# A change to a kernel

A Trainium2 kernel in raw Bass. Each change is traced through the code before it is run; then its result is given, and at the end why.

## The inputs

From the reference program:

~~~python
kernel_name = 'mk_pixart_resid_d2_seqx_r4_0a0f34'
~~~

The reference program's inputs, by name, type and shape:

~~~text
x: float32 [8, 256, 256]
ctx_1024: float32 [8, 120, 256]
condB_tau: float32 [8]
fside_BxS2_0: float32 [8, 120]
L0_xcond_Wq: float32 [256, 256]
L0_xcond_bq: float32 [256]
L0_xcond_Wk: float32 [256, 256]
L0_xcond_bk: float32 [256]
L0_xcond_Wv: float32 [256, 256]
L0_xcond_bv: float32 [256]
L0_xcond_Wo: float32 [256, 256]
L0_xcond_bo: float32 [256]
L0_ffn_ln1_g: float32 [256]
L0_ffn_ln1_b: float32 [256]
L0_ffn_ln2_g: float32 [256]
L0_ffn_ln2_b: float32 [256]
L0_ffn_wq: float32 [256, 256]
L0_ffn_bq: float32 [256]
L0_ffn_wk: float32 [256, 256]
L0_ffn_bk: float32 [256]
L0_ffn_wv: float32 [256, 256]
L0_ffn_bv: float32 [256]
L0_ffn_wo: float32 [256, 256]
L0_ffn_bo: float32 [256]
L0_ffn_gate_w: float32 [256, 8]
L0_ffn_gate_b: float32 [8]
L0_ffn_w1: float32 [8, 256, 1024]
L0_ffn_b1: float32 [8, 1024]
L0_ffn_w2: float32 [8, 1024, 256]
L0_ffn_b2: float32 [8, 256]
L1_xcond_Wq: float32 [256, 256]
L1_xcond_bq: float32 [256]
L1_xcond_Wk: float32 [256, 256]
L1_xcond_bk: float32 [256]
L1_xcond_Wv: float32 [256, 256]
L1_xcond_bv: float32 [256]
L1_xcond_Wo: float32 [256, 256]
L1_xcond_bo: float32 [256]
L1_ffn_Wc: float32 [256, 32, 4]
L1_ffn_bc: float32 [32, 4]
L1_ffn_W1: float32 [32, 4, 256, 32]
L1_ffn_b1: float32 [32, 4, 32]
L1_ffn_W2: float32 [32, 4, 256, 32]
L1_ffn_b2: float32 [32, 4, 256]
~~~

## The kernel

This version passes the check below. Parts that the changes do not touch are left out, as marked.

~~~python
from contextlib import ExitStack
import concourse.bass as bass
from concourse import mybir
from concourse.alu_op_type import AluOpType as ALU
F32 = mybir.dt.float32
BF = mybir.dt.bfloat16
I32 = mybir.dt.int32
U32 = mybir.dt.uint32
ACT = mybir.ActivationFunctionType
AX = mybir.AxisListType
NT = 16
NB = 8
CK = 120
NTILE = 23
EPS = 1e-5
QP = (0, 0, 0, 1, 1, 2)
# ... lines 17 to 25 stand in the diff
    def put(self, fn, waits=(), signal=True):
        token = None
        if self.chained and self.n:
            waits = (*waits, (self.sem, self.n))
        if signal:
            self.n += 1
            token = (self.sem, self.n)
        self.items.append((tuple(w for w in waits if w is not None), fn, self.sem if signal else None))
        return token
    def dma(self, fn, sem, waits=()):
        self.items.append((tuple(w for w in waits if w is not None), fn, (sem,)))
class Dmas:
    def __init__(self, sems):
        self.sems, self.count, self.at = sems, [0] * len(sems), -1
    def group(self, queue, items, waits=()):
        self.at = (self.at + 1) % len(self.sems)
        i = self.at
        before = (self.sems[i], self.count[i]) if self.count[i] else None
        for fn in items:
            queue.dma(fn, self.sems[i], (*waits, before))
            self.count[i] += 16
        return (self.sems[i], self.count[i])
class Ring:
    def __init__(self, bufs):
        self.bufs, self.free, self.at = bufs, [() for _ in bufs], -1
    def take(self):
        self.at = (self.at + 1) % len(self.bufs)
        return self.at, self.bufs[self.at], self.free[self.at]
def program(nc, D, out, stage):
    with ExitStack() as ctx:
        build(nc, D, out, stage, ctx)
# ... lines 57 to 62 stand in the diff
    def size(shape, dt):
        n = 2 if dt == BF else 4
        for s in shape[1:]:
            n *= s
        return (n + 63) // 64 * 64
    class Area:
        def __init__(self, start, end=nc.sbuf_usable_end):
            self.p, self.end = start, end
        def new(self, name, shape, dt=F32):
            t = at(name, shape, dt, self.p)
            self.p += size(shape, dt)
            assert self.p <= self.end, (name, self.p, self.end)
            return t
    def sem(name):
        return ctx.enter_context(nc.semaphore(name))
    pe, act, dve, pool, sp = (Queue(sem(f"s_{n}"), n == "pool") for n in ("pe", "act", "dve", "pool", "sp"))
    dq = Dmas([sem(f"d_q{i}") for i in range(8)])
    dm = Dmas([sem(f"d_m{i}") for i in range(4)])
    do = Dmas([sem(f"d_o{i}") for i in range(4)])
    dw = Dmas([sem(f"d_w{i}") for i in range(16)])
    dz = Dmas([sem(f"d_z{i}") for i in range(3)])
    dy = Dmas([sem(f"d_y{i}") for i in range(3)])
    ds = Dmas([sem("d_s")])
    dg = Dmas([sem(f"d_g{i}") for i in range(16)])
# ... lines 87 to 92 stand in the diff
    vec = g0.new("vec", [128, 160])
    cst = g0.new("cst", [128, 271])
    mhalf = g0.new("mhalf", [128, 16])
    ST = Ring([(g0.new(f"st{i}", [128, 2, 6]), g0.new(f"mv{i}", [128, 2, 2]), g0.new(f"ve{i}", [128, 2]),
                g0.new(f"rs{i}", [128, 2])) for i in range(3)])
# ... lines 98 to 104 stand in the diff
    V_BQ, V_BK = (0, 4, 8), (2, 6, 10)
    V_G1, V_B1, V_G2, V_B2 = 12, 14, 16, 18
    V_TAU, V_BC, V_BM1, V_BF1, V_GB = 20, 28, 29, 61, 125
    C_DESC, C_K128, C_LT, C_J, C_TIE, C_TRI = 0, 8, 24, 152, 175, 207
    def vcol(i):
        return vec[:, i:i + 1]
    def over(ap, n, d):
        return ap.unsqueeze(d).broadcast_to([*ap.shape[:d], n, *ap.shape[d:]])
    M = Ring(MB)
    S = Ring(PS)
    ufree = [()]
    x_ready = [None] * NT
    y_ready = [None] * NT
    def norm(srcs, dsts, waits, dst_waits=()):
        n = len(srcs)
        k, (st, mv, ve, rs), free = ST.take()
        for i, s in enumerate(srcs):
            t = dve.put(lambda e, i=i, s=s: e.bn_stats(st[:, i, :], s), [*waits, *free])
        for i in range(n):
            t = dve.put(lambda e, i=i: e.bn_aggr(mv[:, i, :], st[:, i, :]), [t])
        t = dve.put(lambda e: e.tensor_scalar(ve[:, 0:n], mv[:, 0:n, 1], EPS, None, ALU.add), [t])
        t = pool.put(lambda e: e.tensor_tensor(rs[:, 0:n], ve[:, 0:n], mhalf[:, 0:n], ALU.pow), [t, t_mh])
        yield
        for i in range(n):
            t = dve.put(lambda e, i=i: e.tensor_scalar(dsts[i], srcs[i], mv[:, i, 0:1], rs[:, i:i + 1],
                                                       ALU.subtract, ALU.mult), [t, *dst_waits])
        ST.free[k] = (t,)
        return t
    def finish(g):
        try:
            while True:
                next(g)
        except StopIteration as e:
            return e.value
    def transposed(src, waits, dst, dst_waits, scale=None, bias=None):
        i, bank, free = M.take()
        for tt in range(2):
            for k in range(2):
                tp = pe.put(lambda e, tt=tt, k=k: e.transpose(
                    bank[:, 256 * k + 128 * tt:256 * k + 128 * tt + 128], src[:, tt, 128 * k:128 * k + 128], idf[:, :]),
                    [*waits, t_idf, *free])
        if scale is None:
            t = act.put(lambda e: e.activation(dst[:, :, :], bank[:, :].rearrange("p (k n) -> p k n", k=2),
                                               ACT.Identity), [tp, *dst_waits])
        else:
            for k in range(2):
                t = act.put(lambda e, k=k: e.activation(dst[:, k, :], bank[:, 256 * k:256 * k + 256], ACT.Identity,
                                                        bias=vcol(bias + k), scale=vcol(scale + k)),
                            [tp, t_vec, *dst_waits])
        M.free[i] = (t,)
# ... lines 155 to 180 stand in the diff
            self.O = Ring([(s.new(f"O{tag}_{i}", [128, 2, 256]), s.new(f"L{tag}_{i}", [64, 64])) for i in range(2)])
            self.nm = Ring([s.new(f"nm{tag}_{i}", [128, 16]) for i in range(2)])
# ... lines 183 to 214 stand in the diff
            self.done, self.outs, self.zero_rows = {}, {}, set()
# ... lines 216 to 222 stand in the diff
            bi, b3, bfree = self.sp3.take()
            th = evac(b3[:, 0, :, 0:n], [*waits, *bfree])
            t0 = evac(tq[:, :, 0:n], [*waits, *tfree])
            tb = pool.put(lambda e: e.tensor_tensor(rq[:, :, 0:n], tq[:, :, 0:n], b3[:, 0, :, 0:n], ALU.subtract),
# ... lines 227 to 229 left out
            td = pool.put(lambda e: e.tensor_tensor(b3[:, 2, :, 0:n], rq[:, :, 0:n], b3[:, 1, :, 0:n], ALU.subtract),
# ... lines 231 to 234 left out
        def stack(self, dst, n, bi, b3, parts, waits):
            g = dq.group(sp, [lambda e, i=i, p=p: e.dma_start(dst[16 * i:16 * i + 16, :, 0:n], b3[:, p, :, 0:n])
                              for i, p in enumerate(parts)], waits)
            self.sp3.free[bi] = (g,)
            return g
        def proj(self, L, b, n):
# ... lines 241 to 262 left out
            def send(what, dst, cols, parts):
                bi, b3, ts = split[what]
                sent[what] = self.stack(dst, cols, bi, b3, parts, [*ts, *ends])
            if L.cross:
                kr.append(dq.group(sp, [lambda e: e.dma_start(
                    self.Ks[slot][96:99, :, 0:CK], over(self.dsx[:, b, :], 16, 1))], [self.t_dsx, *ends]))
# ... lines 269 to 275 stand in the diff
                i, bank, free = M.take()
                for half in range(2):
                    for k in range(2):
# ... lines 279 to 417 left out
        def project(self, L, b, n):
# ... lines 419 to 438 left out
            two, rdy = L.res[:, 2 * b:2 * b + 2, :], (x_ready if L.cross else y_ready)
            t = dve.put(lambda e, bank=bank: e.tensor_tensor(
                two, two, bank[:, :].rearrange("p (t d) -> p t d", t=2), ALU.add), [tp, rdy[2 * b]])
# ... lines 442 to 449 stand in the diff
            for g, times in (
# ... lines 451 to 458 stand in the diff
                g, times, done = task
                while done <= len(times) and now >= (times[done] if done < len(times) else times[-1]):
                    done = done + 1 if next(g, g) is not g else 10 ** 6
                    if done == len(times):
# ... lines 463 to 469 stand in the diff
            main = A.heads(L, n)
            for u in range(UN):
# ... lines 472 to 484 stand in the diff
        two = slice(2 * b, 2 * b + 2)
        r = pool.put(lambda e: e.tensor_tensor(x[:, two, :], x[:, two, :], y[:, two, :], ALU.add),
                     [x_ready[2 * b], y_ready[2 * b]])
# ... lines 488 to 492 left out
        hi, h, hfree = hT.take()
        _, ta = transposed(y[:, two, :], [t], h, hfree, V_G2, V_B2)
        yield
        i, bank, free = M.take()
        for tt in range(2):
# ... lines 498 to 501 left out
        hT.free[hi] = (tl,)
        t = dve.put(lambda e: e.tensor_tensor(oh[:, two, :], bank[:, 0:16].rearrange("p (t e) -> p t e", e=8),
                                              over(vec[:, V_GB:V_GB + 8], 2, 1), ALU.add), [tl, t_vec])
# ... lines 505 to 517 stand in the diff
        oneb = area.new("oneb", [128, 128], BF)
        cmp_ = area.new("cmp", [128, 8, 16])
        nt = area.new("nt", [128, 8])
        tri = area.new("tri", [128, 8, 8])
# ... lines 522 to 537 stand in the diff
        def v(fn, *w):
            return dve.put(fn, w)
        lg = oh
# ... lines 541 to 547 left out
        i, bank, free = M.take()
        tp = pe.put(lambda e: e.matmul(bank[:, 0:136], ltb[:, :], ohb[:, :, :], start=True, stop=False),
                    [t_oh, t_lt, *free])
# ... lines 551 to 563 left out
        M.free[i] = (t,)
# ... lines 565 to 572 left out
        def slots(t_):
            return bass.IndirectOffsetOnAxis(ap=pos[:, t_:t_ + 1].bitcast(U32), axis=0)
        t_sc = ds.group(pool, [lambda e, n=n: e.indirect_dma_start(zb, slots(n), y[:, n, :], None)
                               for n in range(NT)], [t_pos, t_zero, *(y_ready[n] for n in range(NT))])
        zin, up_, ups = {}, {}, {}
        def fetch(j):
# ... lines 579 to 585 stand in the diff
                tp = pe.put(lambda e, k=k: e.transpose(bank[:, 128 * k:128 * k + 128], b[:, 128 * k:128 * k + 128],
                                                       idf[:, :]), [g, *free])
            zt.free[i] = (tp,)
            if j + 3 < NTILE:
                fetch(j + 3)
            zi, zz, zfree = zT.take()
            for k in range(2):
# ... lines 593 to 598 stand in the diff
                for k in range(2):
# ... lines 600 to 613 stand in the diff
            load(dve, ("d", j), te[0:1, j:j + 1], [t_te], 7)
            outs = []
            for g in range(2):
# ... lines 617 to 621 left out
                for k in range(4):
                    f = 4 * g + k
                    if g == 0:
                        to = act.put(lambda e, f=f, k=k, bank=bank: e.activation(
                            md[:, f, :], bank[:, 128 * k:128 * k + 128], ACT.Relu,
                            bias=vec[:, bass.ds(vals["a", j] * 8 + (V_BF1 + f), 1)]), [tp, *dfr])
                    else:
                        to = dve.put(lambda e, f=f, k=k, bank=bank: e.tensor_scalar(
                            md[:, f, :], bank[:, 128 * k:128 * k + 128],
                            vec[:, bass.ds(vals["d", j] * 8 + (V_BF1 + f), 1)], 0.0, ALU.add, ALU.max), [tp, *dfr])
# ... lines 632 to 640 stand in the diff
                        [tp, t_b2, *yfr])
            ufree[0] = (t,)
            g = dy.group(sp, [lambda e: e.dma_start(yb[128 * j:128 * j + 128, :], yo[:, :])], [t])
            yt.free[yi] = (g,)
            ydone[j] = g
# ... lines 646 to 759 stand in the diff
                    s = 4 * (8 * b + q) + j
                    for k in range(2):
# ... lines 762 to 778 stand in the diff
                for k in range(2):
                    tp = pe.put(lambda e, q=q, k=k, bank=bank: e.matmul(
# ... lines 781 to 783 left out
                src = bank[:, :].rearrange("p (k s n) -> p k s n", k=2, s=4)
                if q % 2:
                    t = dve.put(lambda e, s=s, src=src: e.tensor_copy(G[:, :, s:s + 4, :], src), [tp])
                else:
                    t = act.put(lambda e, s=s, src=src: e.activation(G[:, :, s:s + 4, :], src, ACT.Identity), [tp])
# ... lines 789 to 800 stand in the diff
                    tp = pe.put(lambda e, n=n, k=k: e.transpose(
                        bank[:, 256 * n + 128 * k:256 * n + 128 * k + 128], G[:, k, :, 2 * m + n], idf[:, :]),
                        [*Yt[-2:], *free])
            yi, yb_, yfr = Yn.take()
            t = dve.put(lambda e: e.tensor_tensor(yb_[:, :, :], bank[:, :].rearrange("p (n d) -> p n d", n=2),
                                                  over(c2[:, :], 2, 1), ALU.add), [tp, t_c2, *yfr])
            M.free[i] = (t,)
            yn[m] = (yi, yb_, t)
        state = {}
        def combine(m):
# ... lines 811 to 821 left out
            if half:
                t = dve.put(lambda e: e.tensor_tensor(x[:, tile, :], x[:, tile, :], ps[:, 0:256], ALU.add), [tp])
# ... lines 824 to 864 stand in the diff
        dx.group(sp, [lambda e: e.dma_start(ov, src[:, :, :])], [*x_ready, *y_ready])
    for s, c in zip(dx.sems, dx.count):
        if c:
            sp.items.append((((s, c),), None, None))
    def run(q, eng):
        seen = {}
        for waits, fn, sm in q.items:
            for s, v in waits:
# ... lines 873 to 889 left out
def _layouts(i):
    import numpy as np
    f = np.float32
    A = {}
# ... lines 894 to 902 left out
    def rows(w):
        return w.reshape(2, 2, 4, 16, 256).transpose(2, 3, 1, 0, 4).reshape(128, -1)
# ... lines 905 to 918 left out
    vec = []
# ... lines 920 to 926 left out
    sel = np.zeros((2, 4, 2, 4, 4, 16, 2), f)
    for h in range(2):
        for j in range(4):
# ... lines 930 to 937 stand in the diff
            S[:, :, h, q, h, q, :] = sel[h, :, :, q].reshape(4, 2, 128)
    A["sel"] = np.ascontiguousarray(S.reshape(64, 2, 4, 128))
# ... lines 940 to 960 left out
    A = _layouts(i)
    arrays = {f"in_{k}": v for k, v in A.items()}
    D = {k: nc.dram_tensor(f"in_{k}", v.shape, mybir.dt.from_np(v.dtype), kind="ExternalInput").ap()
         for k, v in A.items()}
# ... lines 965 to 968 left out
~~~

## The check

Each version is built for the chip and then run in the instruction-level simulator with its race detector on. The run must end, and the outputs must be finite and agree with the reference within bounds. A version can fail by a data race, a semaphore race, a deadlock, NaN or inf, wrong values, a read of memory that it has not written, or a refusal by the build. The simulator fills memory that was never written with NaN and refuses most reads of bytes that still belong to an earlier tile. The race detector takes semaphore waits and drains, with what follows from them, as order. Queue order serves between TensorE's matmuls and transposes, except in the row-tile case below; on another engine it does not order a compute instruction's write after an earlier compute instruction's read, whatever the distance. It also counts as data races, when nothing orders them, two engines on one PSUM bank and 32-partition quadrant, reads included; two matmuls from different row tiles of one tiling mode into one bank and quadrant; and two Pool instructions in which different Q7 cores both read or both write the same 16 partitions, the cores being counted from each operand's start partition. A wait on an engine's compute instruction covers its earlier compute instructions. Most reads of SBUF or PSUM bytes last written under another tensor's name are refused, padding included.

## Change 1, to the kernel above

~~~diff
--- before.py
+++ after.py
@@ -17,9 +17,12 @@
 KP = (0, 1, 2, 0, 1, 0)
 T_CROSS = (-3.7, -3.4, -2.95, -2.75, -2.5, -2.25)
 T_SELF = (-4.0, -3.8, -3.6, -3.3, -2.95, -2.75, -2.5, -2.25)
+EARLY = (0, 0.1, 0.9)
 T_MAX = (-1.75, -0.55)
 T_PROJECT = (1.4, 1.65, 1.9)
 T_AFTER = (2.1, 2.35, 2.6, 2.85)
+T_FRONT = (2.1, 2.35, 2.6, 2.85, 3.1, 3.35)
+T_BEFORE = (-4.8, -3.95)
 class Queue:
     def __init__(self, sem, chained=False):
         self.sem, self.n, self.items, self.chained = sem, 0, [], chained
@@ -57,6 +60,7 @@
 def build(nc, D, out, stage, ctx):
     zb = nc.dram_tensor("zb", (NTILE * 128, 256), F32, kind="Internal").ap()
     yb = nc.dram_tensor("yb", (NTILE * 128, 256), F32, kind="Internal").ap()
+    ones = D["ones"].bitcast(BF)
     base = [nc.sbuf_base + (-nc.sbuf_base) % 64]
     def at(name, shape, dt, off):
         return nc.alloc_sbuf_tensor_at(name, shape, dt, offset=off)
@@ -87,6 +91,7 @@
     dx = Dmas([sem(f"d_x{i}") for i in range(4)])
     g0 = Area(base[0])
     x = g0.new("x", [128, NT, 256])
+    y_at = g0.p
     y = g0.new("y", [128, NT, 256])
     idf = g0.new("idf", [128, 128])
     idb = g0.new("idb", [128, 128], BF)
@@ -98,7 +103,7 @@
     oh = g0.new("oh", [128, NT, 8])
     gw = g0.new("gw", [128, 2, 8])
     hT = Ring([g0.new(f"ghT{i}", [128, 2, 256]) for i in range(2)])
-    nxt = g0.p
+    pos = g0.new("pos", [128, NT], I32)
     PS = [nc.alloc_psum_tensor(f"PS{i}", [128, 1024], F32) for i in range(2)]
     U = nc.alloc_psum_tensor("U", [128, 512], F32)
     MB = [nc.alloc_psum_tensor(f"MB{i}", [128, 512], F32) for i in range(3)]
@@ -155,26 +160,26 @@
         return tp, t
     t_vec = dw.group(sp, [lambda e: e.dma_start(vec[:, 0:133], D["vec"])])
     xv = D["x"].rearrange("(t p) d -> p t d", p=128)
-    for i in range(8):
+    def load_x(i):
         x_ready[2 * i] = x_ready[2 * i + 1] = dw.group(
-            act, [lambda e, i=i: e.dma_start(x[:, 2 * i:2 * i + 2, :], xv[:, 2 * i:2 * i + 2, :])])
+            sp, [lambda e: e.dma_start(x[:, 2 * i:2 * i + 2, :], xv[:, 2 * i:2 * i + 2, :])])
+    load_x(0)
     t_idf = dw.group(sp, [lambda e: e.dma_start(idf[:, :], D["idf"])])
     t_mh = pool.put(lambda e: e.memset(mhalf[:, :], -0.5))
     t_idb = dve.put(lambda e: e.tensor_copy(idb[:, :], idf[:, :]), [t_idf])
     class Layer:
-        def __init__(self, n, W):
+        def __init__(self, n, W, waits=()):
             self.n, self.cross = n, n != 1
-            self.t_W = dw.group(sp, [lambda e: e.dma_start(W[:, :], D[f"W{n}"])])
+            self.t_W = dw.group(sp, [lambda e: e.dma_start(W[:, :], D[f"W{n}"])], waits)
             self.wq, self.wk, self.wv, self.wo = (
                 W[:, 512 * i:512 * i + 512].rearrange("p (k n) -> p k n", k=2) for i in range(4))
             self.bv, self.bo = W[:, 2048:2304], W[:, 2304:2560]
             self.res = x if self.cross else y
     class Attention:
-        def __init__(self, tag, small, mid_, big, ksw):
-            self.ksw = ksw
-            s, m, g = small, mid_, big
-            self.ctx = s.new(f"ctx{tag}", [128, 2, NB * CK])
-            self.t_ctx = dw.group(sp, [lambda e: e.dma_start(self.ctx[:, :, :], D["ctx"])])
+        def __init__(self, tag, small, region, ksw, waits=()):
+            self.ksw, self.waits = ksw, waits
+            s, m = small(), region()
+            self.ctx = region(131072 - 8192).new(f"ctx{tag}", [128, 2, NB * CK])
             self.tb = s.new(f"tb{tag}", [128, 2, 8])
             self.dsx = s.new(f"dsx{tag}", [3, NB, CK], BF)
             self.Ub = Ring([s.new(f"Ub{tag}_{i}", [128, 2, 2, 256]) for i in range(2)])
@@ -183,32 +188,35 @@
             self.Mh = Ring([s.new(f"Mh{tag}_{i}", [128, 32], BF) for i in range(4)])
             self.mT = Ring([s.new(f"mT{tag}_{i}", [32, 256], BF) for i in range(2)])
             self.sel = s.new(f"sel{tag}", [64, 2, 4, 128])
-            self.t_sel = dw.group(sp, [lambda e: e.dma_start(self.sel[:, :, :, :], D["sel"])])
             self.z = Ring([m.new(f"z{tag}_{i}", [128, 2, 256]) for i in range(2)])
             self.zT = Ring([m.new(f"zT{tag}_{i}", [128, 2, 256]) for i in range(2)])
             self.tq = Ring([m.new(f"tq{tag}_{i}", [128, 2, 256]) for i in range(2)])
             self.rq = Ring([m.new(f"rq{tag}_{i}", [128, 2, 256]) for i in range(2)])
             self.sp3 = Ring([m.new(f"sp{tag}_{i}", [128, 3, 2, 256], BF) for i in range(4)])
-            self.Qs = [g.new(f"Qs{tag}_{i}", [128, 16, 256], BF) for i in range(4)]
-            self.Ks = [g.new(f"Ks{tag}_{i}", [128, 16, ksw], BF) for i in range(4)]
-            self.Va = [g.new(f"Va{tag}_{i}", [128, 2, 16, 32]) for i in range(4)]
-            self.P = Ring([g.new(f"P{tag}_{i}", [128, 1024]) for i in range(3)])
+            stacks = m.new(f"QK{tag}", [128, 4, 4096 + 16 * ksw], BF)
+            self.Qs = [stacks[:, i, 0:4096].rearrange("p (h n) -> p h n", h=16) for i in range(4)]
+            self.Ks = [stacks[:, i, 4096:].rearrange("p (h n) -> p h n", h=16) for i in range(4)]
+            vt = 1 if ksw == CK else 2
+            self.Va = [m.new(f"Va{tag}_{i}", [128, vt, 16, 32]) for i in range(4)]
+            self.P = Ring([m.new(f"P{tag}_{i}", [128, 1024]) for i in range(3)])
+            assert m.p <= m.end - (8192 if vt == 2 else 131072 - 98304)
             dr, dr1 = self.tq.bufs[0][0:8, 0, 0:CK], self.tq.bufs[1][0:8, 0, 0:CK]
             dsp = self.sp3.bufs[0][0:8, :, 0, 0:CK]
+            t = dw.group(sp, [lambda e: e.dma_start(dr, D["delta"])], waits)
+            self.t_ctx = dw.group(sp, [lambda e: e.dma_start(self.ctx[:, :, :], D["ctx"])], waits)
             self.t_ones = [dw.group(sp, [
-                lambda e, i=i: e.dma_start(self.Qs[i][96:99, :, :], D["ones"][0:3, 0:4096]) for i in range(4)] + [
-                lambda e, i=i: e.dma_start(self.Ks[i][99:101, :, :], D["ones"][0:2, 0:16 * ksw]) for i in range(4)])]
+                lambda e: e.dma_start(stacks[96:99, :, 0:4096], ones[0:3, :].rearrange("p (s n) -> p s n", s=4)),
+                lambda e: e.dma_start(stacks[99:101, :, 4096:], ones[0:2, 0:64 * ksw].rearrange(
+                    "p (s n) -> p s n", s=4))], waits)]
             for i in range(4):
-                self.t_va = pool.put(lambda e, i=i: e.memset(self.Va[i][:, :, :, 1:32:2], 1.0))
-            for half in range(2):
-                self.t_tb = None
-            t = dw.group(sp, [lambda e: e.dma_start(dr, D["delta"])])
+                self.t_va = pool.put(lambda e, i=i: e.memset(self.Va[i][:, :, :, 1:32:2], 1.0), waits)
             t = dve.put(lambda e: e.tensor_copy(dsp[:, 0, :], dr), [t])
             t = dve.put(lambda e: e.tensor_tensor(dr1, dr, dsp[:, 0, :], ALU.subtract), [t])
             t = dve.put(lambda e: e.tensor_copy(dsp[:, 1, :], dr1), [t])
             t = dve.put(lambda e: e.tensor_tensor(dsp[:, 2, :], dr1, dsp[:, 1, :], ALU.subtract), [t])
             self.t_dsx = dw.group(sp, [lambda e, i=i: e.dma_start(self.dsx[i:i + 1, :, :], dsp[:, i, :])
                                        for i in range(3)], [t])
+            self.t_sel = dw.group(sp, [lambda e: e.dma_start(self.sel[:, :, :, :], D["sel"])], waits)
             self.tq.free = [(t,), (t,)]
             self.sp3.free[0] = (self.t_dsx,)
             self.q_ready, self.k_ready, self.v_ready, self.m_ready = {}, {}, {}, {}
@@ -216,7 +224,8 @@
         def bias(self, L):
             for half in range(2):
                 self.t_tb = dve.put(lambda e, half=half: e.tensor_scalar(
-                    self.tb[:, half, :], vec[:, V_TAU:V_TAU + 8], vcol(V_BQ[L.n] + half), None, ALU.mult), [t_vec])
+                    self.tb[:, half, :], vec[:, V_TAU:V_TAU + 8], vcol(V_BQ[L.n] + half), None, ALU.mult),
+                    [t_vec, *self.waits])
         def split(self, evac, waits, n):
             ti, tq, tfree = self.tq.take()
             ri, rq, rfree = self.rq.take()
@@ -269,7 +278,7 @@
             elif slot not in self.zero_rows:
                 self.zero_rows.add(slot)
                 kr.append(dq.group(sp, [lambda e: e.dma_start(
-                    self.Ks[slot][96:99, :, :], D["ones"][3:6, 0:16 * self.ksw])], ends))
+                    self.Ks[slot][96:99, :, :], ones[3:6, 0:16 * self.ksw].rearrange("p (h n) -> p h n", h=16))], ends))
             for what, w, vb in (("q", L.wq, V_BQ), ("k", L.wk, V_BK)):
                 ext = L.cross and what == "k"
                 cols = 256 if what == "q" else NK
@@ -442,8 +451,13 @@
             M.free[i] = (t,)
             rdy[2 * b] = rdy[2 * b + 1] = t
             yield
-    def pipeline(work, after):
-        N, tasks = len(work), []
+    def snap():
+        ts = [(q.sem, q.n) for q in (pe, act, dve, pool) if q.n]
+        for d in (dq, dm, do, dz, dy):
+            ts += [(s, c) for s, c in zip(d.sems, d.count) if c]
+        return ts
+    def pipeline(work, after, others):
+        N, tasks = len(work), [[g, times, 0] for g, times in others]
         def even(pieces, first, last):
             return [first + (last - first) * i / pieces for i in range(pieces)]
         for n, (A, L, b) in enumerate(work):
@@ -451,8 +465,9 @@
                     (A.proj(L, b, n), T_CROSS if L.cross else T_SELF),
                     (A.maxima(L, n), even(11 if L.cross else 19, *T_MAX)),
                     (A.project(L, b, n), T_PROJECT),
-                    (after(L, b), T_AFTER)):
-                tasks.append([g, [n + t for t in times], 0])
+                    (after(L, b), T_AFTER if L.n == 1 else T_FRONT)):
+                early = EARLY[n] if n < 3 and times[0] < -2 else n
+                tasks.append([g, [early + t for t in times], 0])
         tasks.sort(key=lambda task: task[1][0])
         def sides(now):
             for task in tasks:
@@ -463,7 +478,7 @@
                         finish(g)
                         done = 10 ** 6
                 task[2] = done
-        for n in range(-40, 0):
+        for n in range(-60, 0):
             sides(n / 10)
         for n, (A, L, b) in enumerate(work):
             UN = 8 if L.cross else 16
@@ -472,13 +487,12 @@
                 next(main)
                 sides(n + (u + 1) / UN)
             next(main, None)
-        for u in range(16):
-            sides(N + u / 4)
+        for u in range(48):
+            sides(N + u / 8)
     vals = {}
     def load(q, key, ap, waits, top):
         q.put(lambda e: vals.__setitem__(key, e.value_load(ap, min_val=0, max_val=top)), waits, signal=False)
     gate_t = [None]
-    t_gw = dw.group(sp, [lambda e: e.dma_start(gw[:, :, :], D["gw"])])
     def gate(L, b):
         if L.n != 1:
             return
@@ -505,13 +519,9 @@
         M.free[i] = (t,)
         gate_t[0] = t
         yield
-    def moe_by_token(area):
-        w1 = area.new("mw1", [128, 8, 2, 1024])
-        w2 = area.new("mw2", [128, 8, 8, 256])
+    def moe_by_token(area, w1, w2, t_w1, t_w2):
         b2 = area.new("mb2", [128, 8, 256])
-        t_b2 = dw.group(sp, [lambda e: e.dma_start(b2[:, :, :], D["b2"])])
-        t_w1 = dw.group(act, [lambda e, k=k: e.dma_start(w1[:, k, :, :], D["mw1"][k]) for k in range(8)])
-        t_w2 = dw.group(act, [lambda e, k=k: e.dma_start(w2[:, k, :, :], D["mw2"][k]) for k in range(8)])
+        t_b2 = dw.group(sp, [lambda e: e.dma_start(b2[:, :, :], D["b2"])], snap())
         mx = area.new("mx", [128, NT])
         ohb = area.new("ohb", [128, NT + 1, 8], BF)
         ltb = area.new("ltb", [128, 128], BF)
@@ -522,16 +532,15 @@
         binc = area.new("binc", [128, 8])
         rk = area.new("rk", [128, NT, 8])
         posf = area.new("posf", [128, NT])
-        pos = area.new("pos", [128, NT], I32)
         tej = area.new("tej", [128, NTILE, 8])
         tef = area.new("tef", [128, NTILE])
         te = area.new("te", [128, NTILE], I32)
         zt = Ring([area.new(f"zt{i}", [128, 256]) for i in range(3)])
         zT = Ring([area.new(f"mzT{i}", [128, 2, 128]) for i in range(2)])
-        mid = Ring([area.new(f"mid{i}", [128, 1024]) for i in range(2)])
-        mdT = Ring([area.new(f"mdT{i}", [128, 8, 128]) for i in range(2)])
+        mid = Ring([area.new(f"mid{i}", [128, 1024]) for i in range(1)])
+        mdT = Ring([area.new(f"mdT{i}", [128, 8, 128]) for i in range(1)])
         yt = Ring([area.new(f"yt{i}", [128, 256]) for i in range(3)])
-        t_lt = pool.put(lambda e: e.tensor_copy(ltb[:, :], cst[:, C_LT:C_LT + 128]), [t_cst])
+        t_lt = pool.put(lambda e: e.tensor_copy(ltb[:, :], cst[:, C_LT:C_LT + 128]), [t_cst, *snap()])
         t_lt = pool.put(lambda e: e.memset(oneb[:, :], 1.0))
         t_lt = pool.put(lambda e: e.memset(ohb[:, NT, :], 0.0))
         tl = gate_t[0]
@@ -579,7 +588,8 @@
             i, b, free = zt.take()
             g = dz.group(sp, [lambda e: e.dma_start(b[:, :], zb[128 * j:128 * j + 128, :])], [t_sc, *free])
             zin[j] = (i, b, g)
-        def front(j):
+        zts = {}
+        def rows(j):
             i, b, g = zin.pop(j)
             bi, bank, free = M.take()
             for k in range(2):
@@ -593,6 +603,9 @@
                 ta = act.put(lambda e, k=k: e.activation(zz[:, k, :], bank[:, 128 * k:128 * k + 128], ACT.Identity,
                                                          bias=vcol(V_B2 + k), scale=vcol(V_G2 + k)), [tp, *zfree])
             M.free[bi] = (ta,)
+            zts[j] = (zi, zz, ta)
+        def first(j):
+            zi, zz, ta = zts.pop(j)
             load(pe, ("e", j), te[0:1, j:j + 1], [t_te], 7)
             si, ps, sfr = S.take()
             for f in range(2):
@@ -600,14 +613,15 @@
                     tp = pe.put(lambda e, f=f, k=k: e.matmul(
                         ps[:, 512 * f:512 * f + 512], zz[:, k, :],
                         w1[:, bass.ds(vals["e", j], 1), k, 512 * f:512 * f + 512], start=k == 0, stop=k == 1),
-                        [ta, t_w1, *sfr])
+                        [ta, *t_w1, *sfr])
             zT.free[zi] = (tp,)
             mi, m, mfr = mid.take()
             ta = act.put(lambda e: e.activation(m[:, 0:512], ps[:, 0:512], ACT.Identity), [tp, *mfr])
             tb = dve.put(lambda e: e.tensor_copy(m[:, 512:1024], ps[:, 512:1024]), [tp, *mfr])
             S.free[si] = (ta, tb)
             ups[j] = (mi, m, ta, tb)
-        def back(j):
+        downs = {}
+        def between(j):
             mi, m, ta, tb = ups.pop(j)
             di, md, dfr = mdT.take()
             load(act, ("a", j), te[0:1, j:j + 1], [t_te], 7)
@@ -632,9 +646,12 @@
                 M.free[bi] = (to,)
                 outs.append(to)
             mid.free[mi] = (tp,)
+            downs[j] = (di, md, outs)
+        def second(j):
+            di, md, outs = downs.pop(j)
             for f in range(8):
                 tp = pe.put(lambda e, f=f: e.matmul(U[:, 0:256], md[:, f, :], w2[:, bass.ds(vals["e", j], 1), f, :],
-                                                    start=f == 0, stop=f == 7), [*outs, t_w2, *ufree[0]])
+                                                    start=f == 0, stop=f == 7), [*outs, *t_w2, *ufree[0]])
             mdT.free[di] = (tp,)
             yi, yo, yfr = yt.take()
             t = dve.put(lambda e: e.tensor_tensor(yo[:, :], U[:, 0:256], b2[:, bass.ds(vals["d", j], 1), :], ALU.add),
@@ -646,114 +663,135 @@
         ydone = {}
         for j in range(3):
             fetch(j)
-        front(0)
+        rows(0)
+        first(0)
+        rows(1)
         for j in range(NTILE):
+            if j + 2 < NTILE:
+                rows(j + 2)
+            between(j)
             if j + 1 < NTILE:
-                front(j + 1)
-            back(j)
-        gat = [dg.group(pool, [lambda e, n=n: e.indirect_dma_start(y[:, n, :], None, yb, slots(n))],
-                        [t_sc, *ydone.values()]) for n in range(NT)]
-        for n in range(NT):
-            x_ready[n] = dve.put(lambda e, n=n: e.tensor_tensor(x[:, n, :], x[:, n, :], y[:, n, :], ALU.add), [gat[n]])
-    def moe_by_expert(area):
-        wc = area.new("wc", [128, 2, 128])
-        t_wc = dw.group(sp, [lambda e: e.dma_start(wc[:, :, :], D["wc"])])
-        v1 = area.new("v1", [128, 2, 128, 32])
-        t_v1 = dw.group(sp, [lambda e: e.dma_start(v1[:, :, :, :], D["v1"])])
-        v2 = area.new("v2", [128, 32, 256])
-        t_v2 = dw.group(sp, [lambda e: e.dma_start(v2[:, :, :], D["v2"])])
-        c2 = area.new("c2", [128, 256])
-        t_c2 = dw.group(sp, [lambda e: e.dma_start(c2[:, :], D["c2"])])
-        zT = area.new("ezT", [128, 2, 512])
-        perm = area.new("perm", [128, 64, 32])
-        gmx = area.new("gmx", [128, 16])
-        pT = Ring([area.new(f"pT{i}", [128, 4, 128], BF) for i in range(1)])
-        z3 = Ring([area.new(f"z3{i}", [128, 3, 4, 256], BF) for i in range(1)])
-        rz = area.new("rz", [128, 4, 256])
-        G = area.new("G", [128, 2, 128, 64])
-        tmp = area.new("etmp", [128, 8, 64])
-        BD = Ring([area.new(f"BD{i}", [128, 8, 4, 64]) for i in range(1)])
-        for b_ in BD.bufs:
-            t_bd = pool.put(lambda e, b_=b_: e.memset(b_[:, :, :, :], 0.0))
-        t_rd = None
-        zT_free = None
-        rz_free = None
-        perm_t, G_t = {}, []
-        for c in range(4):
-            tiles = range(4 * c, 4 * c + 4)
-            for h_ in (0, 2):
-                t = finish(norm([x[:, 4 * c + h_ + i, :] for i in range(2)], [y[:, 4 * c + h_ + i, :] for i in range(2)],
-                                [x_ready[t] for t in tiles]))
-            zi, z, zfr = z3.take()
-            yc = y[:, 4 * c:4 * c + 4, :]
-            ta = pool.put(lambda e, z=z, yc=yc: e.tensor_copy(z[:, 0, :, :], yc), [t, *zfr])
-            tb = pool.put(lambda e, z=z, yc=yc: e.tensor_tensor(rz[:, :, :], yc, z[:, 0, :, :], ALU.subtract), [ta, rz_free])
-            tc = dve.put(lambda e, z=z: e.tensor_copy(z[:, 1, :, :], rz[:, :, :]), [tb, *zfr])
-            td = dve.put(lambda e, z=z: e.tensor_tensor(z[:, 2, :, :], rz[:, :, :], z[:, 1, :, :], ALU.subtract), [tc])
-            rz_free = td
-            for g in range(2):
-                i, bank, free = M.take()
-                for tt in range(2):
-                    for k in range(2):
-                        tp = pe.put(lambda e, c=c, g=g, tt=tt, k=k, bank=bank: e.transpose(
-                            bank[:, 256 * k + 128 * tt:256 * k + 128 * tt + 128],
-                            y[:, 4 * c + 2 * g + tt, 128 * k:128 * k + 128], idf[:, :]), [t, *free])
-                tz = act.put(lambda e, g=g, bank=bank: e.activation(
-                    zT[:, :, 256 * g:256 * g + 256], bank[:, :].rearrange("p (k n) -> p k n", k=2), ACT.Identity),
-                    [tp, zT_free])
-                M.free[i] = (tz,)
+                first(j + 1)
+            second(j)
+        def back(b):
+            gat = [dg.group(pool, [lambda e, n=n: e.indirect_dma_start(y[:, n, :], None, yb, slots(n))],
+                            [t_sc, *ydone.values()]) for n in (2 * b, 2 * b + 1)]
+            yield
+            for n, g in zip((2 * b, 2 * b + 1), gat):
+                x_ready[n] = dve.put(lambda e, n=n: e.tensor_tensor(x[:, n, :], x[:, n, :], y[:, n, :], ALU.add), [g])
+            yield
+        return back
+    def moe_by_expert(front_area, region, tail):
+        wc = front_area.new("wc", [128, 2, 128])
+        perm = front_area.new("perm", [128, 64, 32])
+        gmx = front_area.new("gmx", [128, 8])
+        G = region(0).new("G", [128, 2, 128, 64])
+        v1 = region(65536).new("v1", [128, 2, 128, 32])
+        v2 = region(98304).new("v2", [128, 32, 256])
+        f = region(98304 + 8192)
+        z2 = f.new("z2", [128, NT, 256], BF)
+        pT = f.new("pT", [128, NT, 128], BF)
+        Yz = Ring([f.new(f"Yz{i}", [128, 2, 256]) for i in range(2)])
+        z01 = at("z01", [128, NT, 2, 256], BF, y_at)
+        BD = Ring([at(f"BD{i}", [128, 8, 4, 64], F32, y_at + 8192 * i) for i in range(2)])
+        c2 = tail.new("c2", [128, 256])
+        Tmp = Ring([tail.new(f"etmp{i}", [128, 8, 64]) for i in range(2)])
+        Yn = Ring([tail.new(f"Yn{i}", [128, 2, 256]) for i in range(2)])
+        t_wc = dw.group(sp, [lambda e: e.dma_start(wc[:, :, :], D["wc"])], snap())
+        parts_t, perm_t, G_t, end = {}, {}, [], []
+        gmx_free = [None]
+        def front(L, b):
+            two = slice(2 * b, 2 * b + 2)
+            zi, zz, zfree = Yz.take()
+            t = yield from norm([x[:, 2 * b + i, :] for i in range(2)], [zz[:, i, :] for i in range(2)],
+                                [x_ready[2 * b]], zfree)
+            yield
+            hi, h, hfree = hT.take()
+            tp, tz = transposed(zz, [t], h, hfree)
+            th = act.put(lambda e: e.activation(z01[:, two, 0, :], zz[:, :, :], ACT.Identity), [t])
+            tb = pool.put(lambda e: e.tensor_tensor(zz[:, :, :], zz[:, :, :], z01[:, two, 0, :], ALU.subtract), [th, tp])
+            yield
             i, bank, free = M.take()
             for k in range(2):
-                tp = pe.put(lambda e, k=k, bank=bank: e.matmul(bank[:, :], wc[:, k, :], zT[:, k, :],
+                tp = pe.put(lambda e, k=k, bank=bank: e.matmul(bank[:, 0:256], wc[:, k, :], h[:, k, :],
                                                                start=k == 0, stop=k == 1), [tz, t_wc, *free])
-            zT_free = tp
-            pc = perm[:, 16 * c:16 * c + 16, :]
-            t1 = act.put(lambda e, pc=pc, bank=bank: e.activation(
-                pc, bank[:, :].rearrange("p (n t) -> p n t", t=32), ACT.Identity, bias=vcol(V_BC)), [tp])
+            hT.free[hi] = (tp,)
+            pc = perm[:, 8 * b:8 * b + 8, :]
+            t1 = act.put(lambda e, bank=bank: e.activation(
+                pc, bank[:, 0:256].rearrange("p (n t) -> p n t", t=32), ACT.Identity, bias=vcol(V_BC)), [tp, t_vec])
             M.free[i] = (t1,)
-            t1 = dve.put(lambda e, pc=pc: e.tensor_tensor(pc, pc, over(cst[:, C_TIE:C_TIE + 32], 16, 1), ALU.add), [t1, t_cst])
-            t1 = dve.put(lambda e, pc=pc: e.tensor_reduce(gmx[:, :], pc, AX.X, ALU.max), [t1])
-            t1 = dve.put(lambda e, pc=pc: e.tensor_tensor(pc, pc, over(gmx[:, :], 32, 2), ALU.is_equal), [t1])
-            for t_ in tiles:
-                perm_t[t_] = t1
+            tc = dve.put(lambda e: e.tensor_copy(z01[:, two, 1, :], zz[:, :, :]), [tb])
+            td = pool.put(lambda e: e.tensor_tensor(z2[:, two, :], zz[:, :, :], z01[:, two, 1, :], ALU.subtract), [tc])
+            Yz.free[zi] = (td,)
+            yield
+            t1 = dve.put(lambda e: e.tensor_tensor(pc, pc, over(cst[:, C_TIE:C_TIE + 32], 8, 1), ALU.add), [t1, t_cst])
+            t1 = dve.put(lambda e: e.tensor_reduce(gmx[:, :], pc, AX.X, ALU.max), [t1, gmx_free[0]])
+            t1 = dve.put(lambda e: e.tensor_tensor(pc, pc, over(gmx[:, :], 32, 2), ALU.is_equal), [t1])
+            gmx_free[0] = t1
+            perm_t[2 * b] = perm_t[2 * b + 1] = t1
+            yield
             i, bank, free = M.take()
-            for tt in range(4):
-                tp = pe.put(lambda e, c=c, tt=tt, bank=bank: e.transpose(
-                    bank[:, 128 * tt:128 * tt + 128], perm[:, 16 * c + 4 * tt:16 * c + 4 * tt + 4, :], idf[:, :]),
+            for tt in range(2):
+                tp = pe.put(lambda e, tt=tt, bank=bank: e.transpose(
+                    bank[:, 128 * tt:128 * tt + 128], perm[:, 8 * b + 4 * tt:8 * b + 4 * tt + 4, :], idf[:, :]),
                     [t1, *free])
-            pi, p_, pfr = pT.take()
-            t2 = act.put(lambda e, p_=p_, bank=bank: e.activation(
-                p_[:, :, :], bank[:, :].rearrange("p (t s) -> p t s", t=4), ACT.Identity), [tp, *pfr])
+            t2 = act.put(lambda e, bank=bank: e.activation(
+                pT[:, two, :], bank[:, 0:256].rearrange("p (t s) -> p t s", t=2), ACT.Identity), [tp])
             M.free[i] = (t2,)
+            parts_t[b] = (t2, th, tc, td)
+            yield
+        def weights():
+            end.extend(snap())
+            end.append(dw.group(sp, [lambda e: e.dma_start(v1[:, :, :, :], D["v1"])], end))
+            end.append(dw.group(sp, [lambda e, q=q: e.dma_start(v2[:, q:q + 8, :], D["v2"][:, q:q + 8, :]) for q in (0, 24)],
+                                end))
+            yield
+        def gathered(b):
             for k in range(2):
-                frees = [f for fr in S.free for f in fr]
-                for tt in range(4):
-                    for r in range(4):
+                i, ps, free = S.take()
+                last = {}
+                for r in range(4):
+                    for tt in range(2):
                         for part in range(3):
-                            o_ = PS[r // 2][:, 512 * (r % 2) + 128 * tt:512 * (r % 2) + 128 * tt + 128]
-                            tp = pe.put(lambda e, o_=o_, r=r, part=part, tt=tt, k=k, z=z, p_=p_: e.matmul(
-                                o_, z[32 * r:32 * r + 32, part, tt, 128 * k:128 * k + 128],
-                                p_[32 * r:32 * r + 32, tt, :], start=part == 0, stop=part == 2),
-                                [t2, td, *frees])
-                for i in range(2):
-                    gd = G[:, k, :, 16 * c:16 * c + 16].rearrange("p s (t r) -> p r t s", r=4)[:, 2 * i:2 * i + 2]
-                    q = (act, dve)[i]
-                    src = PS[i][:, :].rearrange("p (r t s) -> p r t s", r=2, t=4)
-                    for r in range(2):
-                        if i == 0:
-                            tg = q.put(lambda e, gd=gd, src=src, r=r: e.activation(gd[:, r], src[:, r], ACT.Identity), [tp])
-                        else:
-                            tg = q.put(lambda e, gd=gd, src=src, r=r: e.tensor_copy(gd[:, r], src[:, r]), [tp])
-                    S.free[i] = (tg,)
-                    G_t.append(tg)
-            pT.free[pi] = (tp,)
-            z3.free[zi] = (tp,)
-        Yn = Ring([rz[:, 0:2, :], rz[:, 2:4, :]])
-        Yn.free = [(rz_free,), (rz_free,)]
-        Yt = []
-        up = {}
-        tmp_free = [()]
-        def first(b):
+                            tile = 2 * b + tt
+                            z = z2[:, tile, :] if part == 2 else z01[:, tile, part, :]
+                            tp = pe.put(lambda e, z=z, tt=tt, r=r, part=part, ps=ps, tile=tile, k=k: e.matmul(
+                                ps[:, 512 * (r % 2) + 256 * (r // 2) + 128 * tt:][:, 0:128],
+                                z[32 * r:32 * r + 32, 128 * k:128 * k + 128], pT[32 * r:32 * r + 32, tile, :],
+                                start=part == 0, stop=part == 2), [*parts_t[b], *free, last.get(r - 2)])
+                    last[r] = tp
+                dst = G[:, k, :, 8 * b:8 * b + 8].rearrange("p s (t a c) -> p c a t s", a=2, c=2)
+                src = ps[:, :].rearrange("p (c a t s) -> p c a t s", c=2, a=2, t=2)
+                for c in range(2):
+                    d, o_ = dst[:, c], src[:, c]
+                    if k == 0:
+                        t = act.put(lambda e, d=d, o_=o_: e.activation(d, o_, ACT.Identity), [tp, *end[:-2]])
+                    else:
+                        t = dve.put(lambda e, d=d, o_=o_: e.tensor_copy(d, o_), [tp, *end[:-2]])
+                S.free[i] = (t,)
+                G_t.append(t)
+                yield
+        def experts():
+            before = snap()
+            t_c2 = dw.group(sp, [lambda e: e.dma_start(c2[:, :], D["c2"])], before)
+            t_v1, t_v2 = end[-2], [end[-1]] * 4
+            for b in (1, 2):
+                t_v2[b] = dw.group(sp, [lambda e, b=b: e.dma_start(v2[:, 8 * b:8 * b + 8, :], D["v2"][:, 8 * b:8 * b + 8, :])],
+                                   G_t)
+            Tmp.free = [tuple(before) for _ in Tmp.bufs]
+            Yn.free = [tuple(before) for _ in Yn.bufs]
+            for i, b_ in enumerate(BD.bufs):
+                BD.free[i] = (pool.put(lambda e, b_=b_: e.memset(b_[:, :, :, :], 0.0), G_t),)
+            products(t_v1, t_v2)
+            combined(t_c2)
+        Yt, up = [], {}
+        def products(t_v1, t_v2):
+            first(0, t_v1)
+            for b in range(4):
+                if b + 1 < 4:
+                    first(b + 1, t_v1)
+                second(b, t_v2[b])
+        def first(b, t_v1):
             i, bank, free = M.take()
             for q in range(8):
                 for j in range(4):
@@ -762,17 +800,18 @@
                         tp = pe.put(lambda e, q=q, j=j, s=s, k=k: e.matmul(
                             bank[32 * j:32 * j + 32, 64 * q:64 * q + 64], v1[:, k, s, :], G[:, k, s, :],
                             start=k == 0, stop=k == 1), [*G_t, t_v1, *free])
+            ti, tmp, tfree = Tmp.take()
             t = dve.put(lambda e: e.tensor_tensor(tmp[:, :, :], bank[:, :].rearrange("p (q n) -> p q n", q=8),
                                                   over(vec[:, V_BM1 + 8 * b:V_BM1 + 8 * b + 8], 64, 2), ALU.add),
-                        [tp, *tmp_free[0]])
+                        [tp, t_vec, *tfree])
             M.free[i] = (t,)
             bi, bd, bfr = BD.take()
             for j in range(4):
                 ta = act.put(lambda e, j=j: e.activation(bd[32 * j:32 * j + 32, :, j, :], tmp[32 * j:32 * j + 32, :, :],
-                                                         ACT.Relu), [t, t_bd, *bfr])
-            tmp_free[0] = (ta,)
+                                                         ACT.Relu), [t, *bfr])
+            Tmp.free[ti] = (ta,)
             up[b] = (bi, bd, ta)
-        def second(b):
+        def second(b, t_v2):
             bi, bd, ta = up.pop(b)
             for q in range(8):
                 i, bank, free = M.take()
@@ -789,12 +828,9 @@
                 M.free[i] = (t,)
                 Yt.append(t)
             BD.free[bi] = (tp,)
-        for b in range(4):
-            first(b)
-            second(b)
         ov = out.rearrange("(t p) d -> p t d", p=128)
         yn = {}
-        def turn(m):
+        def turn(m, t_c2):
             i, bank, free = M.take()
             for n in range(2):
                 for k in range(2):
@@ -824,41 +860,70 @@
                 S.free[si] = (t,)
                 if tile % 2:
                     dx.group(sp, [lambda e: e.dma_start(ov[:, tile - 1:tile + 1, :], x[:, tile - 1:tile + 1, :])], [t])
-        turn(0)
-        for m in range(32):
-            if m + 1 < 32:
-                turn(m + 1)
-            combine(m)
+        def combined(t_c2):
+            turn(0, t_c2)
+            for m in range(32):
+                if m + 1 < 32:
+                    turn(m + 1, t_c2)
+                combine(m)
+        return front, weights, gathered, experts
+    Wb = [g0.new(f"W_{i}", [128, 2560]) for i in range(2)]
+    s_at = g0.p
+    r_at = s_at + 20288
+    r_end = r_at + 131072
+    def small():
+        return Area(s_at, r_at)
+    def region(off=0):
+        return Area(r_at + off, r_end)
+    w1 = region().new("mw1", [128, 8, 2, 1024])
+    w2 = region(65536).new("mw2", [128, 8, 8, 256])
+    t_w1, t_w2, layers = [], [], [Layer(0, Wb[0])]
+    def third():
+        waits = snap()
+        yield
+        layers.append(Layer(2, Wb[0], waits))
+        yield
+    def expert_weights():
+        for k in range(8):
+            waits = snap()
+            yield
+            t_w1.append(dw.group(sp, [lambda e, k=k: e.dma_start(w1[:, k, :, :], D["mw1"][k])], waits))
+        waits = snap()
+        yield
+        waits = snap()
+        yield
+        for k in range(8):
+            t_w2.append(dw.group(sp, [lambda e, k=k: e.dma_start(w2[:, k, :, :], D["mw2"][k])], waits))
+        yield
+    A = Attention("a", small, region, 256)
+    A.bias(layers[0])
+    for i in range(1, NB):
+        load_x(i)
+    t_gw = dw.group(sp, [lambda e: e.dma_start(gw[:, :, :], D["gw"])])
     t_cst = dw.group(sp, [lambda e: e.dma_start(cst[:, :], D["cst"])])
+    layers.append(Layer(1, Wb[1]))
     t_z0 = pool.put(lambda e: e.memset(y[:, 0, :], 0.0))
     t_zero = dx.group(sp, [lambda e: e.dma_start(zb.rearrange("(a p) d -> p a d", p=128), over(y[:, 0, :], NTILE, 1))],
                       [t_z0])
-    def all_done():
-        ts = [(q.sem, q.n) for q in (pe, act, dve, pool) if q.n]
-        for d in (dq, dm, do, dw, ds, dg, dz, dy, dx):
-            ts += [(s, c) for s, c in zip(d.sems, d.count) if c]
-        for q in (pe, act, dve, pool, sp):
-            q.items.append((tuple(ts), None, None))
-    def areas(start, small, mid_):
-        return Area(start, start + small), Area(start + small, start + small + mid_), Area(start + small + mid_)
-    Wb = [g0.new(f"W_{i}", [128, 2560]) for i in range(2)]
-    nxt = g0.p
-    L0, L1 = Layer(0, Wb[0]), Layer(1, Wb[1])
-    A = Attention("a", *areas(nxt, 27 * 1024 + 768, 28 * 1024), 256)
-    A.bias(L0)
-    pipeline([(A, L0, b) for b in range(NB)] + ([(A, L1, b) for b in range(NB)] if stage >= 2 else []), gate)
+    N = 2 * NB if stage >= 2 else NB
+    pipeline([(A, layers[n // NB], n % NB) for n in range(N)], gate, [] if stage < 3 else [
+        (third(), (NB + 2.5, NB + 3.0)),
+        (expert_weights(), (13.3, 13.6, 13.9, 14.2, 14.4, 14.6, 14.8, 15.1, 15.4, 16.1, 16.3))])
     if stage >= 3:
-        all_done()
-        moe_by_token(Area(nxt - 20480))
+        back = moe_by_token(Area(s_at - 10240, r_at), w1, w2, t_w1, t_w2)
+    if stage == 3:
+        for b in range(NB):
+            finish(back(b))
     if stage >= 4:
-        all_done()
-        L2 = Layer(2, Wb[0])
-        A = Attention("b", *areas(nxt, 27 * 1024 + 768, 28 * 1024), CK)
-        A.bias(L2)
-        pipeline([(A, L2, b) for b in range(NB)], gate)
+        A = Attention("b", small, region, CK, snap())
+        A.bias(layers[2])
+        front, weights, gathered, experts = moe_by_expert(Area(s_at - 10240, s_at), region, Area(s_at - 20480, s_at - 10240))
+        pipeline([(A, layers[2], b) for b in range(NB)], front, [
+            (back(b), [b + t for t in T_BEFORE]) for b in range(NB)] + ([] if stage < 5 else [
+                (weights(), (NB + 0.05,)), *((gathered(b), [max(NB + 0.3 + 0.25 * b, b + 3.5) + t for t in (0, 0.12)])
+                                             for b in range(NB))]))
     if stage >= 5:
-        all_done()
-        moe_by_expert(Area(nxt - 2 * 10240))
+        experts()
     else:
         src = x
         ov = out.rearrange("(t p) d -> p t d", p=128)
@@ -930,8 +995,7 @@
             for g in range(2):
                 for q in range(4):
                     sel[h, j, g, q, j, :, g] = 1.0
-    import ml_dtypes
-    A["ones"] = np.concatenate([np.ones((3, 4096)), np.zeros((3, 4096))]).astype(ml_dtypes.bfloat16)
+    A["ones"] = np.repeat(np.array([0x3F803F80, 0], np.uint32), 3).repeat(8192).reshape(6, 8192).view(f)
     S = np.zeros((4, 2, 2, 4, 2, 4, 128), f)
     for h in range(2):
         for q in range(4):
~~~

### Trace

1. Hunks in order.
- Timing constants: `EARLY = (0, 0.1, 0.9)`, `T_FRONT`, `T_BEFORE = (-4.8, -3.95)`.
- `ones` becomes a bitcast DRAM view. `y_at` is recorded and `pos` moves to `g0`.
- x loads go to sp. `Layer` and `Attention` take waits. Attention is laid out in `small` (20288 B) and `region` (131072 B), with Q and K in one tensor `stacks`.
- `bias` takes the waits. The zero rows of `Ks` use the new view.
- `snap()` is added. `pipeline` takes `others`, early offsets, a prologue from -6.0 and a tail of 48 steps.
- `moe_by_token`: weights come from outside, `mid` and `mdT` have one buffer, the loop is split into rows/first/between/second, and `back(b)` is a generator.
- `moe_by_expert`: split into front/weights/gathered/experts; `z01` and `BD` lie over y, G, v1 and v2 over the region.
- Driver: w1/w2 are prefetched, W2 is loaded in the pipeline, and the `all_done` barriers are gone.

2. Space. `small`: 64 (tb) + 1920 (dsx) + 8192 (Ub) + 4608 (O, L) + 128 (nm) + 256 (Mh) + 1024 (mT) + 4096 (sel) = 20288, exact. `g0`: 32768 (x, y) + 768 + 640 + 1088 + 64 + 768 (ST) + 512 + 64 + 4096 (hT) + 64 (pos) + 20480 (W) = 61312. The end is 61312 + 20288 + 131072 = 212672 above the base. The Trainium skill leaves about 208 KiB = 212992 B, so 320 B remain for the base. The old layout reached 61248 + 28416 + 28672 + 94208 = 212544. The new one adds 128 B; it probably fits, though the base is not printed.

3. Region for attention a: 28672 (z to sp3) + 65536 + 16384 + 12288 = 122880, equal to the assertion's bound. Attention b: 28672 + 48128 + 8192 + 12288 = 97280, under 98304. Both close.

4. Does the w1 prefetch overwrite live stacks? Chunk k covers region bytes 8192k to 8192k+8192, with its snap at `times[k]`. Chunk 0 (z, zT): snap at 13.3, while the last proj step is 15 - 2.25 = 12.75. Slot 0 starts at 28672, so chunk 3 touches it (snap 14.2); if slots follow n % 4 its last user is n = 12, done at 13. Chunk 5 reaches slot 1 (n = 13, done at 14; snap 14.6). Chunk 7 reaches slot 2 (n = 14, done at 15; snap 15.1). w2 uses the snap at 16.1, after the last heads. The slot rule is in left-out lines; under it the times hold.

5. `Layer(2, Wb[0], waits)`: snap at 10.5, last use of W0 in project at 7 + 1.9 = 8.9. Closed by `waits = snap()` in `third`.

6. Token tables lie on W_1 and `small`: 27968 B against 30528. `t_lt` carries `*snap()` and the zb scatter waits `t_pos`, so the later DMAs into `zt` are behind it. `first(j + 1)` is emitted after `between(j)`, whose transposes free `mid`, and `mdT` is freed by `second(j)` before `between(j + 1)`. One buffer of each suffices without a cycle.

7. `gathered`: row tiles r = 0 and r = 2 share bank 0 of `ps`, and 1 and 3 share bank 1. `last.get(r - 2)` makes r = 2 wait for r = 0 and r = 3 for r = 1. Each start/stop group closes before the next starts in its bank, so the clearing of written-bits harms nothing. Closed.

8. `z01` over `y`: tile n occupies 1024 B at `y_at + 1024n` in both. `th` waits the norm result, which follows the DVE add that read y. v2 quarters 1 and 2 lie over z2, pT and Yz and wait `G_t`. Both close.

9. The new overlap of `back(b)` with layer 2's `proj`. Is x complete before `proj` reads it? `back(b)` has times `b - 4.8` and `b - 3.95`: the gathers are put at the first, the DVE adds into x (and the new `x_ready`) at the second. `proj` has `early + T_CROSS`, with `early = EARLY[n] if n < 3`.
- b = 0: add at -3.95, proj starts at -3.7. Fine.
- b = 1: gather -3.8, add -2.95 (run at now = -2.9). proj starts at 0.1 - 3.7 = -3.6, second step about -3.3, third -2.85. Proj is first.
- b = 2: add at -1.95; proj starts at 0.9 - 3.7 = -2.8. Proj is first.
- b = 3: add at -0.95, proj at -0.7. Fine.
- b = 7: add at 3.05, proj at 3.3. Fine.
`EARLY` moved proj for n = 1 and 2 but not `back`. `x_ready[2]` at -3.6 is still the layer-0 project token, so the norm for b = 1 is computed from x without the MoE term.

10. Does that surface as a race or only as values? The opening lines of `proj` are left out; `norm` is printed and `L.res` is x for a cross layer. If the first step runs its statistics and the second its apply, then at about -3.3 DVE gets two `tensor_scalar` reads, `x[:, 2, :]` and `x[:, 3, :]`. The second waits the first (`t` is carried in the loop), so only the second read stays uncovered. A `transposed` in the same step adds PE and ACT work, no DVE wait. The next scheduled work is at now = -2.9. Sorted by first time, `back(1)` (-3.8) precedes proj 0 (-3.7) and proj 1 (-3.6), so DVE next gets the adds in place: `x[:, n, :] + y[:, n, :]` with the sole wait `[g]`.

11. Does `g` order the add after the reads? The gathers were put at -3.8, with waits `[t_sc, *ydone.values()]`, all older than the norm. Nothing links the apply on `x[:, 3, :]` to the add writing `x[:, 3, :]`. The detector does not accept DVE queue order for a write after an earlier read. This is an unordered write after read.

12. For b = 2 the apply is at -2.5 and the add at -1.9, with other DVE work between whose waits may cover the read. There the damage may be values only.

13. Weighing. Certain from the printed times: blocks 1 and 2 of layer 2 start before the MoE sum is added to x, so a run that got to the comparison would be wrong. Met earlier, and nearly as firm, is the DVE apply read of `x[:, 3, :]` against the in-place add that waits only on the gather. The forecast is a data race on x, with wrong values as the alternative if a left-out wait covers the read.

Verdict before the run: it fails with a data race (chance of passing: 6 in 100).

### Result

The version failed with a data race.

~~~text
RaceCondition: Single-core race (core 0)
READ(x_49) without proper synchronization with prior op WRITE(x_49) which is DVE instruction #780, but this READ is only synchronized with DVE instructions through #779.
Prior Instruction I-11115 : DVE TensorTensor wait:S[d_g2]>=16 out=[dt.float32@x_49_set+512:[[4096, 128], [1, 256]]] in=[dt.float32@x_49_set+512:[[4096, 128], [1, 256]], dt.float32@y_50_set+512:[[4096, 128], [1, 256]]] op=AluOpType.add  update:S[s_dve]++1
Current Instruction I-12360 :  PL TensorTensor wait:S[s_pool]>=136 out=[dt.float32@x_49_set+512:[[4096, 128], [1, 512]]] in=[dt.float32@x_49_set+512:[[4096, 128], [1, 512]], dt.float32@W_0_73_set+2304:[[2560, 128], [0, 2], [1, 256]]] op=AluOpType.add  update:S[s_pool]++1
~~~

## Trying a fix

Step 9 found this fault for b = 1. DVE #780 is the add of `back(1)` into `x[:, 2, :]` (+512). The Pool instruction I-12360, likely of `proj`, reads tiles 2 and 3, covered only through #779. `back` must take the `EARLY` offsets too, for b = 2 as well.

~~~diff
--- before.py
+++ after.py
@@ -920,5 +920,5 @@
         front, weights, gathered, experts = moe_by_expert(Area(s_at - 10240, s_at), region, Area(s_at - 20480, s_at - 10240))
         pipeline([(A, layers[2], b) for b in range(NB)], front, [
-            (back(b), [b + t for t in T_BEFORE]) for b in range(NB)] + ([] if stage < 5 else [
+            (back(b), [(EARLY[b] if b < 3 else b) + t for t in T_BEFORE]) for b in range(NB)] + ([] if stage < 5 else [
                 (weights(), (NB + 0.05,)), *((gathered(b), [max(NB + 0.3 + 0.25 * b, b + 3.5) + t for t in (0, 0.12)])
                                              for b in range(NB))]))
~~~

The adds move to -3.85 for b = 1 and -3.05 for b = 2, before their `proj` at -3.6 and -2.8, so `x_ready` holds the add's token when `proj` takes it. The gathers at -4.7 and -3.9 lie inside the prologue and wait only on older work, so no cycle arises. Buffers and counts stay the same. The risk left is a second fault in the reused region or the new expert stage, hidden so far. Chance of passing: 83 in 100.

The patched version passed the check.

The pass confirms that moving the adds of `back` for b = 1 and 2 ahead of `proj` is enough; the patched version was not run on a chip. It cures the fault: the consumer now takes the add's token. No wait is added and the overlap stays; only two blocks' gathers and adds come earlier. That I-12360 belongs to `proj` was a guess at left-out lines, marked likely. No other printed place needs mending.

## Why change 1 failed

A token orders only what it held when it was taken, and the message's rule is that a read needs a synchronisation that reaches the write. Before the change, every MoE add was put before layer 2's pipeline, so `x_ready` already held its token, and `all_done()` made each queue wait for all earlier work.

A chip would be harmed: the Trainium skill's overview page says engines synchronise only through semaphores, so either in-place add can be lost. If `proj` starts with its norm, whose call stands in left-out lines, that norm also uses x without the MoE term.

The trace in hindsight. Step 9 decided it, and its times recount correctly. Its naming of the token at -3.6 as the layer-0 project token is unsupported: the printed `gate` later adds `y` into `x` on Pool, and whether it renews `x_ready` stands in left-out lines. Either token is older than the MoE add, so the finding holds. Steps 10, 11 and 13 rest the race on the DVE apply read of `x[:, 3, :]`, but the message names another pair: a Pool read of tiles 2 and 3 against the DVE write of tile 2. Whether the DVE pair also lacks order is not shown. Step 10 was a guess over left-out opening lines of `proj`, and step 4's slot rule also rested on left-out lines. The space sums of steps 2 and 3 recount, and the build of the patched version settles that they fit. Block 2, step 12's case, had the same misorder in the printed times; the patched version moves its add to -3.05.

To carry over. When a barrier between phases is replaced by tasks with scheduled times, compare for every block the time at which the producer renews its ready token with the time at which the consumer takes it, above all for blocks whose offset is shifted by a special table such as `EARLY`.
